# A change to a kernel

A Trainium2 kernel in Tile for eight cores. Each change is traced through the code before it is run; then its result is given, and at the end why.

## The inputs

From the reference program:

~~~python
kernel_name = 'mk_adaln_d1_jaxref_r4_a360af'
~~~

The reference program's inputs, by name, type and shape, before any split over the cores:

~~~text
L0_attn_x: bfloat16 [4, 1024, 512]
L0_attn_w_qkv: bfloat16 [1536, 512]
L0_attn_w_proj: bfloat16 [512, 512]
L0_attn_b_proj: bfloat16 [512]
L0_ffn_gate_w: bfloat16 [8, 512]
L0_ffn_router_bias: bfloat16 [8]
L0_ffn_W1: bfloat16 [8, 512, 352]
L0_ffn_W3: bfloat16 [8, 512, 352]
L0_ffn_W2: bfloat16 [8, 352, 512]
L0_ffn_sw1: bfloat16 [704, 512]
L0_ffn_sw3: bfloat16 [704, 512]
L0_ffn_sw2: bfloat16 [512, 704]
L0_c: bfloat16 [4, 512]
L0_wmod: bfloat16 [512, 3072]
~~~

## The kernel

This version passes the check below.

~~~python
from concourse import mybir
import concourse.bass as bass
from concourse.kernels.custom_comms.operand import get_peer_info
from concourse.libnrt import ArmIdentity, PhysicalAddress, TRN2_NUM_CORES_PER_NODE, logical_to_physical_core_id
ACT = mybir.ActivationFunctionType
ALU = mybir.AluOpType
ET = mybir.EngineType
BF = mybir.dt.bfloat16
F32 = mybir.dt.float32
F32R = mybir.dt.float32r
U32 = mybir.dt.uint32
def input_shard_spec():
    return {
        "L0_attn_x": (("core_a", "core_b"), "hbm", None),
        "L0_c": (("core_a", "core_b"), None),
    }
def bass_arm(k):
    return ArmIdentity(k, n=TRN2_NUM_CORES_PER_NODE)
def root_of(arm):
    return PhysicalAddress.from_phys(logical_to_physical_core_id(arm.logical - arm.logical % 8, arm.node_id_4), node_id=arm.node_id_4)
def kernel(tc, ins, outs):
    nc = tc.nc
    out = outs[0][:, :, :].rearrange("b n c -> (b n) c")
    x_in = ins["L0_attn_x"][0]
    GROUPS = [list(range(8))]
    with (
        tc.sbuf_pool(name="wp", bufs=1) as wp,
        tc.sbuf_pool(name="act", bufs=1) as ap,
        tc.psum_pool(name="ps", bufs=1) as ps,
        tc.manual_schedule(engines={ET.PE, ET.Pool, ET.DVE, ET.Activation}),
    ):
        def mm(shape=(128, 512), dt=F32):
            return ps.tile(list(shape), dt, name="mm", tag="mm", bufs=4)
        def tp(shape, dt):
            return ps.tile(list(shape), dt, name="tp", tag="tp", bufs=2)
        def sm(shape):
            return ps.tile(list(shape), F32, name="sm", tag="sm", bufs=2)
        x = ap.tile([128, 4, 512], BF, name="x", tag="x")
        nc.sync.dma_start(out=x[:], in_=x_in.rearrange("(t p) c -> p t c", p=128))
        cc = ap.tile([128, 4], BF, name="cc")
        nc.scalar.dma_start(out=cc[:], in_=ins["L0_c"][0].rearrange("(k p) -> p k", p=128), allow_slow_non_contiguous=True)
        wq_n = ap.tile([128, 12, 512], BF, name="wq_n", tag="t24")
        wmod = ap.tile([128, 4, 3072], BF, name="wmod", tag="wmod")
        wpj_n = ap.tile([128, 4, 512], BF, name="wpj_n", tag="wpj_n")
        wq_v = ins["L0_attn_w_qkv"][:, :].rearrange("(o p) c -> p o c", p=128)
        wmod_v = ins["L0_wmod"][:, :].rearrange("(k p) n -> p k n", p=128)
        nc.sync.dma_start(out=wq_n[:, 4:8], in_=wq_v[:, 4:8])
        nc.scalar.dma_start(out=wmod[:, :, 0:1024], in_=wmod_v[:, :, 0:1024])
        nc.sync.dma_start(out=wq_n[:, 8:12], in_=wq_v[:, 8:12])
        nc.scalar.dma_start(out=wq_n[:, 0:4], in_=wq_v[:, 0:4])
        nc.sync.dma_start(out=wpj_n[:], in_=ins["L0_attn_w_proj"][:, :].rearrange("(o p) c -> p o c", p=128))
        bp1 = ap.tile([1, 512], BF, name="bp1")
        nc.sync.dma_start(out=bp1[:], in_=ins["L0_attn_b_proj"][:].rearrange("(o c) -> o c", o=1))
        nc.sync.dma_start(out=wmod[:, :, 1024:1536], in_=wmod_v[:, :, 1024:1536])
        rbB = ap.tile([128, 8], BF, name="rbB")
        nc.sync.dma_start(out=rbB[:], in_=ins["L0_ffn_router_bias"][:].partition_broadcast(128))
        gw_n = ap.tile([8, 512], BF, name="gw_n")
        nc.sync.dma_start(out=gw_n[:], in_=ins["L0_ffn_gate_w"][:, :])
        nc.sync.dma_start(out=wmod[:, :, 1536:3072], in_=wmod_v[:, :, 1536:3072])
        sw2_n = ap.tile([128, 4, 704], BF, name="sw2_n", tag="hs")
        nc.sync.dma_start(out=sw2_n[:], in_=ins["L0_ffn_sw2"][:, :].rearrange("(o p) c -> p o c", p=128))
        idf = wp.tile([128, 128], F32, name="idf")
        nc.gpsimd.memset(idf[:], 0.0)
        nc.gpsimd.affine_select(out=idf[:], in_=idf[:], compare_op=ALU.not_equal, fill=1.0, base=0,
                                pattern=[[-1, 128]], channel_multiplier=1)
        idb = wp.tile([128, 128], BF, name="idb")
        nc.gpsimd.tensor_copy(idb[:], idf[:])
        iota8 = wp.tile([128, 8], F32, name="iota8")
        nc.gpsimd.iota(iota8[:], pattern=[[1, 8]], base=0, channel_multiplier=0, allow_small_or_imprecise_dtypes=True)
        oneb = wp.tile([128, 128], BF, name="oneb")
        nc.gpsimd.memset(oneb[:], 1.0)
        ltri = wp.tile([128, 128], BF, name="ltri")
        nc.gpsimd.affine_select(out=ltri[:], in_=oneb[:], compare_op=ALU.is_gt, fill=0.0, base=0,
                                pattern=[[1, 128]], channel_multiplier=-1)
        one8 = wp.tile([128, 8], F32, name="one8")
        nc.gpsimd.memset(one8[:], 1.0)
        mhalf = wp.tile([128, 1], F32, name="mhalf")
        nc.gpsimd.memset(mhalf[:], -0.5)
        warm = ap.tile([128, 1], F32, name="warm")
        nc.scalar.activation(warm[:], mhalf[:], ACT.Silu)
        zsc = ap.tile([128, 4, 1536], BF, name="zsc")
        cs = ap.tile([128, 4], F32, name="cs")
        nc.scalar.activation(cs[:], cc[:], ACT.Silu)
        def ln_stats(src, name):
            st = ap.tile([128, 4, 6], F32, name=name + "st")
            mv = ap.tile([128, 4, 2], F32, name=name + "mv")
            rs = ap.tile([128, 4], F32, name=name + "rs")
            nm = ap.tile([128, 4], F32, name=name + "nm")
            return st, mv, rs, nm
        def ln_a(src, bufs, t):
            st, mv, rs, nm = bufs
            nc.vector.bn_stats(st[:, t, :], src)
            nc.vector.bn_aggr(mv[:, t, :], st[:, t, :])
            nc.vector.tensor_scalar_add(mv[:, t, 1:2], mv[:, t, 1:2], 1e-5)
            nc.gpsimd.tensor_tensor(rs[:, t:t + 1], mv[:, t, 1:2], mhalf[:], ALU.pow)
        def ln_b(src, dst, bufs, t):
            st, mv, rs, nm = bufs
            nc.vector.scalar_tensor_tensor(nm[:, t:t + 1], mv[:, t, 0:1], -1.0, rs[:, t:t + 1], ALU.mult, ALU.mult)
            nc.scalar.activation(dst[:, t, :], src, ACT.Identity, bias=nm[:, t:t + 1], scale=rs[:, t:t + 1])
        z1 = ap.tile([128, 4, 512], F32, name="z1", tag="z")
        b1 = ln_stats(x, "l1")
        st1, mv1, rs1, nm1 = b1
        for t in range(4):
            nc.vector.bn_stats(st1[:, t, :], x[:, t, :])
            nc.vector.bn_aggr(mv1[:, t, :], st1[:, t, :])
        nc.vector.tensor_scalar_add(mv1[:, :, 1], mv1[:, :, 1], 1e-5)
        nc.gpsimd.tensor_tensor(rs1[:], mv1[:, :, 1], mhalf[:].to_broadcast([128, 4]), ALU.pow)
        nc.gpsimd.memset(zsc[:, :, 1024:1536], 0.0)
        def keep_warm(n, pf=None):
            pf = mm() if pf is None else pf
            for _ in range(n):
                nc.tensor.matmul(pf[:, 0:128], oneb[:], idb[:], start=True, stop=True)
        wqT = ap.tile([128, 4, 1536], F32R, name="wqT", tag="wqT")
        flip = [0]
        def evac(dst, src):
            flip[0] ^= 1
            if flip[0]:
                nc.vector.tensor_copy(dst, src)
            else:
                nc.scalar.copy(dst, src)
        def trans_w(nat, nblk, dst, tail=None):
            sizes = [128] * nblk
            if tail:
                sizes[-1] = tail
            for k in range(4):
                for b0 in range(0, nblk, 8):
                    bl = list(range(b0, min(b0 + 8, nblk)))
                    pt = tp([128, 1024], BF)
                    n = 0
                    for b in bl:
                        s = sizes[b]
                        nc.tensor.transpose(pt[:, n:n + s], nat[0:s, b, k * 128:(k + 1) * 128], idb[0:s, 0:s])
                        n += s
                    nc.scalar.copy(dst[:, k, b0 * 128:b0 * 128 + n], pt[:, 0:n])
        def trans_q(j):
            for k in range(4):
                pt = mm((128, 512), BF)
                for o in range(4):
                    nc.tensor.transpose(pt[:, o * 128:(o + 1) * 128], wq_n[:, 4 * j + o, k * 128:(k + 1) * 128], idb[:])
                evac(wqT[:, k, j * 512:(j + 1) * 512], pt[:])
        keep_warm(24)
        trans_q(1)
        keep_warm(12)
        chl = ap.tile([128, 4, 2], BF, name="chl")
        nc.vector.tensor_copy(chl[:, :, 0], cs[:])
        nc.vector.tensor_tensor(chl[:, :, 1], cs[:], chl[:, :, 0], ALU.subtract)
        nc.vector.scalar_tensor_tensor(nm1[:], mv1[:, :, 0], -1.0, rs1[:], ALU.mult, ALU.mult)
        for t in range(4):
            if t % 2:
                nc.vector.tensor_scalar(z1[:, t, :], x[:, t, :], rs1[:, t:t + 1], nm1[:, t:t + 1], ALU.mult, ALU.add)
            else:
                nc.scalar.activation(z1[:, t, :], x[:, t, :], ACT.Identity, bias=nm1[:, t:t + 1], scale=rs1[:, t:t + 1])
        modc = ap.tile([128, 5, 4], F32, name="modc")
        pms = ap.tile([128, 5, 4, 2], F32, name="pms")
        def mods_mm(lo, hi, cp):
            pm = sm([128, 5, 4, 2])
            for i in range(lo, hi):
                j = (0, 1, 3, 4, 5)[i]
                for m in range(4):
                    for k in range(4):
                        nc.tensor.matmul(pm[:, i, m, :], wmod[:, k, j * 512 + m * 128:j * 512 + (m + 1) * 128],
                                         chl[:, k, :], start=k == 0, stop=k == 3)
            cp(pms[:, lo:hi], pm[:, lo:hi])
        def mods_fin(lo, hi):
            nc.vector.tensor_tensor(modc[:, lo:hi], pms[:, lo:hi, :, 0], pms[:, lo:hi, :, 1], ALU.add)
            for i in (1, 3):
                if lo <= i < hi:
                    nc.vector.tensor_scalar_add(modc[:, i, :], modc[:, i, :], 1.0)
        mods_mm(0, 2, nc.vector.tensor_copy)
        mods_fin(0, 2)
        hT = ap.tile([128, 4, 512], F32R, name="hT", tag="tC")
        for k in range(4):
            pt = mm()
            for t in range(4):
                nc.tensor.transpose(pt[:, t * 128:(t + 1) * 128], z1[:, t, k * 128:(k + 1) * 128], idf[:])
            if k % 2:
                nc.vector.tensor_scalar(hT[:, k, :], pt[:], modc[:, 1, k:k + 1], modc[:, 0, k:k + 1], ALU.mult, ALU.add)
            else:
                nc.scalar.activation(hT[:, k, :], pt[:], ACT.Identity, bias=modc[:, 0, k:k + 1], scale=modc[:, 1, k:k + 1])
        trans_q(2)
        self_f = ap.tile([48, 4, 4, 32], F32, name="self_f", tag="w2k", bufs=2)
        nc.gpsimd.memset(self_f[:], 0.0)
        for b0 in (0, 32):
            nc.gpsimd.affine_select(out=self_f[:], in_=self_f[:], compare_op=ALU.not_equal, fill=1.0, base=-b0,
                                    pattern=[[-4, 4], [-1, 4], [0, 32]], channel_multiplier=1)
        selr = wp.tile([48, 4, 128], F32R, name="selr")
        nc.vector.tensor_copy(selr[:], self_f[:].rearrange("r c h i -> r c (h i)"))
        rdr = ap.tile([48, 512], F32R, name="rdr", tag="rdr")
        nc.vector.memset(rdr[:].bitcast(F32), 0.0)
        crep = ap.tile([128, 4, 2, 128], BF, name="crep", tag="c2k")
        nc.vector.tensor_copy(crep[:], chl[:].unsqueeze(3).to_broadcast([128, 4, 2, 128]))
        ks = ap.tile([128, 4, 512], F32R, name="ks", tag="tA")
        ksa = ap.tile([128, 512], F32, name="ksa", tag="w2k", bufs=2)
        ksr = ap.tile([128, 512], F32R, name="ksr", tag="w2k", bufs=2)
        vs = ap.tile([128, 4, 512], F32R, name="vs", tag="tB")
        for t in range(4):
            pk = mm()
            for k in range(4):
                nc.tensor.matmul(pk[:], hT[:, k, t * 128:(t + 1) * 128], wqT[:, k, 512:1024], start=k == 0, stop=k == 3)
            nc.vector.tensor_relu(ks[:, t, :], pk[:])
            if t:
                nc.gpsimd.tensor_tensor(ksr[:] if t == 3 else ksa[:], ksa[:] if t > 1 else ks[:, 0, :], ks[:, t, :], ALU.add)
            pv = mm()
            for k in range(4):
                nc.tensor.matmul(pv[:], hT[:, k, t * 128:(t + 1) * 128], wqT[:, k, 1024:1536], start=k == 0, stop=k == 3)
            nc.scalar.copy(vs[:, t, :], pv[:])
        onesr = ap.tile([128, 128], F32R, name="onesr")
        nc.vector.tensor_copy(onesr[:], oneb[:])
        pay = ap.tile([128, 4, 34], F32, name="pay")
        pvk = mm()
        pks = sm([128, 4, 2])
        for c in range(4):
            cs_ = slice(c * 128, (c + 1) * 128)
            for t in range(4):
                nc.tensor.matmul(pvk[:, cs_], vs[:, t, cs_], ks[:, t, cs_], start=t == 0, stop=t == 3)
        for c in range(4):
            nc.tensor.matmul(pks[:, c, :], ksr[:, c * 128:(c + 1) * 128], onesr[:, 0:2], start=True, stop=True)
        pvk4 = pvk[:].rearrange("p (c q) -> p c q", c=4)
        for h in range(4):
            r = slice(32 * h, 32 * h + 32)
            nc.vector.tensor_copy(pay[r, :, 0:32], pvk4[r, :, r])
        nc.vector.tensor_copy(pay[:, :, 32:34], pks[:])
        every = ap.tile([128, 8, 136], F32, name="every", tag="every")
        with tc.collective(replica_groups=GROUPS, shared_outs=[every[:]], sems=1) as cl:
            (rs_,) = cl.sems
            inc = cl.remote_dma_broadcast_einops(every[:], pay[:].rearrange("p c f -> p (c f)"), remote_sem=rs_, repeat="R p f -> S p R f")
            cl.wait_inc(rs_, inc, acquire=[every[:]])
        BDf = ap.tile([128, 4, 128], F32, name="BDf", tag="tA")
        nc.gpsimd.memset(BDf[:], 0.0)
        KSf = ap.tile([128, 64], F32, name="KSf")
        nc.gpsimd.memset(KSf[:], 0.0)
        pg = mm()
        n = 0
        for k in range(4):
            for s in range(2):
                nc.tensor.matmul(pg[:], crep[:, k, s, :], wmod[:, k, 1024:1536], start=n == 0, stop=n == 7)
                n += 1
        gg = wp.tile([128, 512], F32, name="gg")
        mag = ap.tile([128, 512], F32, name="mag", tag="w2k", bufs=2)
        sg = ap.tile([128, 512], F32, name="sg", tag="w2k", bufs=2)
        nc.scalar.copy(gg[:], pg[:])
        nc.vector.tensor_scalar(mag[:], gg[:], 0.25, 0.25, ALU.max, ALU.subtract)
        nc.vector.tensor_scalar(sg[:], gg[:], 0.0, 0.5, ALU.is_ge, ALU.mult)
        nc.vector.tensor_scalar(gg[:], gg[:], -0.25, None, ALU.min)
        nc.gpsimd.tensor_tensor(mag[:], mag[:], sg[:], ALU.add)
        nc.gpsimd.tensor_tensor(gg[:], gg[:], mag[:], ALU.add)
        trans_q(0)
        mods_mm(2, 5, nc.scalar.copy)
        BD = ap.tile([128, 4, 128], F32R, name="BD", tag="c2k")
        KS = ap.tile([128, 64], F32R, name="KS")
        ev = every[:].rearrange("p r (c f) -> p r c f", c=4)
        tot = ap.tile([128, 4, 34], F32, name="tot")
        both = ap.tile([128, 2, 136], F32, name="both")
        pid = nc.vector.partition_id()
        pb = nc.vector.snap((pid // 2) * 2, min_val=0, max_val=6)
        nc.vector.tensor_copy(both[:], every[:, bass.ds(pb, 2), :])
        nc.vector.tensor_tensor(tot[:].rearrange("p c f -> p (c f)"), both[:, 0, :], both[:, 1, :], ALU.add)
        for h in range(4):
            r = slice(32 * h, 32 * h + 32)
            nc.vector.tensor_copy(BDf[r, :, r], tot[r, :, 0:32])
            nc.vector.tensor_copy(KSf[r, h:64:20], tot[r, :, 32])
        nc.vector.tensor_copy(KS[:], KSf[:])
        nc.vector.tensor_copy(BD[:], BDf[:])
        qT = ap.tile([128, 4, 512], F32R, name="qT", tag="tD")
        for o in range(4):
            pq = mm()
            for k in range(4):
                nc.tensor.matmul(pq[:], wqT[:, k, o * 128:(o + 1) * 128], hT[:, k, :], start=k == 0, stop=k == 3)
            nc.scalar.activation(qT[:, o, :], pq[:], ACT.Relu)
        wpT = ap.tile([128, 4, 512], F32R, name="wpT", tag="z")
        trans_w(wpj_n, 4, wpT)
        x2 = ap.tile([128, 4, 512], F32, name="x2", tag="tC")
        gab = ap.tile([1, 512], F32R, name="gab", tag="w2k", bufs=2)
        nc.gpsimd.tensor_tensor(gab[:], gg[0:1, :], bp1[:], ALU.mult)
        gT = wp.tile([128, 4, 8], BF, name="gT")
        pgt = tp([128, 32], BF)
        for k in range(4):
            nc.tensor.transpose(pgt[:, k * 8:(k + 1) * 8], gw_n[:, k * 128:(k + 1) * 128], idb[0:8, 0:8])
        nc.vector.tensor_copy(gT[:], pgt[:].rearrange("p (k e) -> p k e", k=4))
        s13 = ap.tile([128, 2, 4, 704], BF, name="s13", tag="s13")
        s1T, s3T = s13[:, 0], s13[:, 1]
        swn = ap.tile([128, 12, 512], BF, name="swn", tag="t24")
        for i, nme in enumerate(("sw1", "sw3")):
            src = ins["L0_ffn_" + nme]
            nc.sync.dma_start(out=swn[:, 6 * i:6 * i + 5, :], in_=src[0:640, :].rearrange("(o p) c -> p o c", p=128))
            nc.sync.dma_start(out=swn[0:64, 6 * i + 5, :], in_=src[640:704, :])
        s2T = wp.tile([128, 6, 512], BF, name="s2T")
        def sw_group(g, cp):
            pt = ps.tile([128, 704], BF, name="sm", tag="sm", bufs=2)
            if g < 8:
                for b in range(6):
                    n = 128 if b < 5 else 64
                    nc.tensor.transpose(pt[:, b * 128:b * 128 + n], swn[0:n, 6 * (g // 4) + b, (g % 4) * 128:(g % 4 + 1) * 128], idb[0:n, 0:n])
                cp(s13[:, g // 4, g % 4, :], pt[:])
            else:
                f = g - 8
                w = 128 if f < 5 else 64
                for o in range(4):
                    nc.tensor.transpose(pt[0:w, o * 128:(o + 1) * 128], sw2_n[:, o, f * 128:f * 128 + w], idb[:])
                cp(s2T[0:w, f, :], pt[0:w, 0:512])
        W1f = ap.tile([128, 8 * 1408 + 32], BF, name="W1f", tag="wmod")
        W1 = W1f[:, 0:8 * 1408].rearrange("p (e k h) -> p e k h", e=8, k=4)
        W3f = wp.tile([128, 8 * 1408 + 32], BF, name="W3f")
        W3 = W3f[:, 0:8 * 1408].rearrange("p (e k h) -> p e k h", e=8, k=4)
        W2 = ap.tile([128, 8, 3, 512], BF, name="W2", tag="wqT")
        for e in range(8):
            nc.sync.dma_start(out=W1[:, e], in_=ins["L0_ffn_W1"][e].rearrange("(k p) h -> p k h", p=128))
            nc.sync.dma_start(out=W3[:, e], in_=ins["L0_ffn_W3"][e].rearrange("(k p) h -> p k h", p=128))
            nc.sync.dma_start(out=W2[:, e, 0:2, :], in_=ins["L0_ffn_W2"][e, 0:256, :].rearrange("(k p) h -> p k h", p=128))
            nc.sync.dma_start(out=W2[0:96, e, 2, :], in_=ins["L0_ffn_W2"][e, 256:352, :])
        nc.gpsimd.memset(W2[96:128, :, 2, :], 0.0)
        pdt = sm([16, 512])
        for c in range(4):
            nc.tensor.matmul(pdt[:], KS[:, c * 16:(c + 1) * 16], qT[:, c, :], start=c == 0, stop=c == 3)
        dts = ap.tile([16, 512], F32, name="dts", tag="w2k", bufs=2)
        nc.scalar.copy(dts[:], pdt[:])
        M = ap.tile([128, 4, 512], F32R, name="M", tag="tA")
        pMs = []
        for c in range(4):
            pM = mm()
            nc.tensor.matmul(pM[:], BD[:, c, :], wpT[:, c, :], start=True, stop=True)
            pMs.append(pM)
        pden = sm([128, 4, 16])
        for t in range(4):
            nc.tensor.transpose(pden[:, t, :], dts[:, t * 128:(t + 1) * 128], idf[0:16, 0:16])
        rden = ap.tile([128, 4, 16], F32, name="rden")
        nc.vector.tensor_scalar_add(rden[:], pden[:], 1e-15)
        nc.vector.reciprocal(rden[:], rden[:])
        mtmp = ap.tile([128, 2, 512], F32, name="mtmp", tag="hl")
        for c in (2, 3):
            nc.scalar.copy(mtmp[:, c - 2, :], pMs[c][:])
            nc.gpsimd.tensor_tensor(M[:, c, :], mtmp[:, c - 2, :], gg[:], ALU.mult)
        for c in (0, 1):
            nc.vector.tensor_tensor(M[:, c, :], pMs[c][:], gg[:], ALU.mult)
        sw_group(0, nc.scalar.copy)
        prd = tp([16, 512], F32)
        for t in range(4):
            nc.tensor.transpose(prd[:, t * 128:(t + 1) * 128], rden[:, t, :], idf[:])
        nc.scalar.copy(rdr[0:16, :], prd[:])
        nc.vector.tensor_tensor(rdr[32:48, :], prd[:], rdr[0:16, :], ALU.subtract)
        sw_group(1, nc.scalar.copy)
        sw_group(2, nc.scalar.copy)
        sw_group(3, nc.scalar.copy)
        qn = ap.tile([128, 4, 512], F32R, name="qn", tag="tB")
        for c in range(4):
            pB = mm()
            nc.tensor.matmul(pB[:], selr[:, c, :], rdr[:], start=True, stop=True)
            if c:
                nc.vector.tensor_tensor(qn[:, c, :], pB[:], qT[:, c, :], ALU.mult)
            else:
                qtmp = ap.tile([128, 512], F32, name="qtmp", tag="w2k", bufs=2)
                nc.scalar.copy(qtmp[:], pB[:])
                nc.gpsimd.tensor_tensor(qn[:, c, :], qtmp[:], qT[:, c, :], ALU.mult)
        for g in (4, 5):
            sw_group(g, nc.scalar.copy)
        mods_fin(2, 5)
        gbc = wp.tile([128, 4], F32, name="gbc")
        gbt = ap.tile([128, 2, 4], F32, name="gbt")
        nc.vector.tensor_scalar(gbt[:, 0, :], modc[:, 4, :], -1.0, 0.25, ALU.mult, ALU.max)
        nc.vector.tensor_tensor(gbt[:, 0, :], modc[:, 4, :], gbt[:, 0, :], ALU.max)
        nc.vector.tensor_scalar(gbt[:, 1, :], modc[:, 4, :], 0.0, 2.0, ALU.is_ge, ALU.mult)
        nc.vector.scalar_tensor_tensor(gbc[:], gbt[:, 1, :], 1.0, gbt[:, 0, :], ALU.subtract, ALU.mult)
        for o in range(4):
            nc.scalar.activation(sw2_n[:, o, :], sw2_n[:, o, :], ACT.Copy, scale=gbc[:, o:o + 1])
        z2 = ap.tile([128, 4, 512], F32, name="z2", tag="z")
        b2 = ln_stats(x2, "l2")
        z2b = ap.tile([128, 4, 512], BF, name="z2b", tag="every")
        hh = ap.tile([128, 4, 512], BF, name="hh")
        hl = ap.tile([128, 4, 512], BF, name="hl", tag="hl")
        pas = []
        plg = sm([128, 4, 8])
        def attn(t):
            pa = mm()
            pas.append(pa)
            nc.tensor.matmul(pa[:], idb[:], x[:, t, :], start=True, stop=False)
            nc.tensor.matmul(pa[:], onesr[0:1, :], gab[:], start=False, stop=False)
            for c in (1, 2, 3, 0):
                nc.tensor.matmul(pa[:], qn[:, c, t * 128:(t + 1) * 128], M[:, c, :], start=False, stop=c == 0)
            ln_a(pa[:], b2, t)
        def transposed(t):
            pt = tp([128, 4, 128], F32) if t != 2 else sm([128, 4, 128])
            for k in range(4):
                nc.tensor.transpose(pt[:, k, :], z2[:, t, k * 128:(k + 1) * 128], idf[:])
            hm = ap.tile([128, 4, 128], F32, name="hm", tag="c2k" if t == 2 else "w2k", bufs=1 if t == 2 else 2)
            ts = slice(t * 128, (t + 1) * 128)
            for k in range(4):
                if t == 2:
                    nc.vector.tensor_scalar(hm[:, k, :], pt[:, k, :], modc[:, 3, k:k + 1], modc[:, 2, k:k + 1], ALU.mult, ALU.add)
                else:
                    nc.scalar.activation(hm[:, k, :], pt[:, k, :], ACT.Identity, bias=modc[:, 2, k:k + 1], scale=modc[:, 3, k:k + 1])
            eng = nc.vector if t > 1 else nc.gpsimd
            eng.tensor_copy(hh[:, :, ts], hm[:])
            eng.tensor_tensor(hl[:, :, ts], hm[:], hh[:, :, ts], ALU.subtract)
        def logits(t):
            n = 0
            for src in (hh, hl):
                for k in range(4):
                    nc.tensor.matmul(plg[:, t, :], src[:, k, t * 128:(t + 1) * 128], gT[:, k, :], start=n == 0, stop=n == 7)
                    n += 1
        def norm(t):
            nc.vector.tensor_scalar(z2[:, t, :], pas[t][:], b2[1][:, t, 0:1], b2[2][:, t:t + 1], ALU.subtract, ALU.mult)
        iota_s = ap.tile([128, 1024], mybir.dt.float16, name="iota_s", tag="rdr")
        nc.gpsimd.iota(iota_s[:], pattern=[[1, 1024]], base=0, channel_multiplier=0, allow_small_or_imprecise_dtypes=True)
        attn(0)
        attn(1)
        norm(0)
        attn(2)
        norm(1)
        nc.scalar.copy(x2[:, 0, :], pas[0][:])
        attn(3)
        norm(2)
        norm(3)
        nc.scalar.copy(x2[:, 1, :], pas[1][:])
        transposed(0)
        transposed(1)
        pf_ = mm()
        keep_warm(8, pf_)
        transposed(2)
        keep_warm(7, pf_)
        transposed(3)
        logits(0)
        keep_warm(20, pf_)
        sw_group(6, nc.scalar.copy)
        sw_group(7, nc.scalar.copy)
        nc.scalar.copy(x2[:, 2, :], pas[2][:])
        for t in (1, 2, 3):
            logits(t)
        nc.gpsimd.memset(W1f[:, 8 * 1408:], 0.0)
        nc.gpsimd.memset(W3f[:, 8 * 1408:], 0.0)
        sc = ap.tile([128, 4, 8], F32, name="sc")
        nc.scalar.activation(sc[:], plg[:], ACT.Tanh, scale=0.5)
        for t in range(4):
            nc.gpsimd.tensor_copy(z2b[:, t, :], z2[:, t, :])
        nc.scalar.copy(x2[:, 3, :], pas[3][:])
        for g in (8, 9, 10):
            sw_group(g, nc.scalar.copy)
        nc.vector.tensor_scalar(sc[:], sc[:], 0.5, 0.5, ALU.mult, ALU.add)
        sel = ap.tile([128, 4, 8], F32, name="sel")
        nc.vector.tensor_tensor(sel[:], sc[:], rbB[:].unsqueeze(1).to_broadcast([128, 4, 8]), ALU.add)
        mx = ap.tile([128, 4, 8], F32, name="mx")
        mi = ap.tile([128, 4, 8], U32, name="mi")
        for t in range(4):
            nc.vector.max(mx[:, t, :], sel[:, t, :])
            nc.vector.max_index(mi[:, t, :], mx[:, t, :], sel[:, t, :])
        mif = ap.tile([128, 4, 2], F32, name="mif")
        nc.vector.tensor_copy(mif[:], mi[:, :, 0:2])
        io = iota8[:].unsqueeze(1).to_broadcast([128, 4, 8])
        M12 = ap.tile([128, 2, 4, 8], F32, name="M12")
        for j in range(2):
            nc.vector.tensor_tensor(M12[:, j], io, mif[:, :, j:j + 1].to_broadcast([128, 4, 8]), ALU.is_equal)
        maskb = ap.tile([128, 4, 8], BF, name="maskb")
        nc.vector.tensor_tensor(maskb[:], M12[:, 0], M12[:, 1], ALU.add)
        keep_warm(14, pf_)
        prk = sm([128, 5, 8])
        for t in range(4):
            for j in range(t):
                nc.tensor.matmul(prk[:, t, :], oneb[:], maskb[:, j, :], start=j == 0, stop=False)
            nc.tensor.matmul(prk[:, t, :], ltri[:], maskb[:, t, :], start=t == 0, stop=True)
        for t in range(4):
            nc.tensor.matmul(prk[:, 4, :], oneb[:], maskb[:, t, :], start=t == 0, stop=t == 3)
        for g in (11, 12, 13):
            sw_group(g, nc.scalar.copy)
        hs = ap.tile([128, 6, 512], BF, name="hs", tag="hs")
        def glu(dst, w, lh1, lh3, eng):
            pa_, pb_ = mm(), mm()
            for k in range(4):
                nc.tensor.matmul(pa_[0:w, :], lh1(k), hh[:, k, :], start=k == 0, stop=k == 3)
            for k in range(4):
                nc.tensor.matmul(pb_[0:w, :], lh3(k), hh[:, k, :], start=k == 0, stop=k == 3)
            sl_ = ap.tile([128, 512], BF, name="sl_", bufs=2)
            nc.scalar.activation(sl_[0:w, :], pa_[0:w, :], ACT.Silu)
            if eng is nc.gpsimd:
                sb_ = ap.tile([128, 512], BF, name="sb_", tag="w2k", bufs=2)
                nc.scalar.copy(sb_[0:w, :], pb_[0:w, :])
                eng.tensor_tensor(dst, sb_[0:w, :], sl_[0:w, :], ALU.mult)
            else:
                eng.tensor_tensor(dst, pb_[0:w, :], sl_[0:w, :], ALU.mult)
        def shared_up(f):
            w = 128 if f < 5 else 64
            glu(hs[0:w, f, :], w, lambda k: s1T[:, k, f * 128:f * 128 + w], lambda k: s3T[:, k, f * 128:f * 128 + w],
                nc.gpsimd if f < 2 else nc.vector)
        shared_up(0)
        rk = ap.tile([128, 5, 8], F32, name="rk")
        nc.vector.tensor_copy(rk[:], prk[:])
        cum = ap.tile([128, 8], F32, name="cum")
        nc.vector.tensor_tensor_scan(cum[:], one8[:], rk[:, 4, :], 0.0, ALU.mult, ALU.add)
        nc.vector.tensor_tensor(cum[:], cum[:], rk[:, 4, :], ALU.subtract)
        cnt = ap.tile([1, 2, 8], mybir.dt.int32, name="cnt")
        nc.vector.tensor_scalar_max(cnt[:, 0, :], rk[0:1, 4, :], 1.0)
        nc.vector.tensor_copy(cnt[:, 1, :], cum[0:1, :])
        pe_ = ap.tile([128, 4, 8], F32, name="pe_")
        nc.vector.tensor_tensor(pe_[:], rk[:, 0:4, :], cum[:].unsqueeze(1).to_broadcast([128, 4, 8]), ALU.add)
        t12 = ap.tile([128, 2, 4, 8], F32, name="t12")
        nc.vector.tensor_tensor(t12[:], M12[:], pe_[:].unsqueeze(1).to_broadcast([128, 2, 4, 8]), ALU.mult)
        posf = ap.tile([128, 2, 4], F32, name="posf")
        nc.vector.tensor_reduce(posf[:], t12[:], mybir.AxisListType.X, ALU.add)
        oh = [ap.tile([128, 4, 1024], BF, name=f"oh{j}", tag=("tA", "tB")[j]) for j in range(2)]
        ohs = ap.tile([128, 4, 1024], BF, name="ohs", tag="z")
        with tc.high_priority():
            for t in range(4):
                for j in range(2):
                    nc.vector.tensor_scalar(oh[j][:, t, :], iota_s[:], posf[:, j, t:t + 1], None, ALU.is_equal)
                (nc.vector if t % 2 else nc.gpsimd).tensor_tensor(ohs[:, t, :], oh[0][:, t, :], oh[1][:, t, :], ALU.add)
        gt = ap.tile([128, 2, 4], F32, name="gt")
        nc.vector.tensor_tensor(t12[:], M12[:], sc[:].unsqueeze(1).to_broadcast([128, 2, 4, 8]), ALU.mult)
        nc.vector.tensor_reduce(gt[:], t12[:], mybir.AxisListType.X, ALU.add)
        gs = ap.tile([128, 4], F32, name="gs")
        nc.vector.tensor_tensor(gs[:], gt[:, 0, :], gt[:, 1, :], ALU.add)
        nc.vector.tensor_scalar_max(gs[:], gs[:], 1e-12)
        nc.vector.reciprocal(gs[:], gs[:])
        gtb = ap.tile([128, 2, 4], F32, name="gtb")
        nc.vector.tensor_tensor(gtb[:], gt[:], gs[:].unsqueeze(1).to_broadcast([128, 2, 4]), ALU.mult)
        def gated(t):
            nc.vector.tensor_scalar(oh[0][:, t, :], oh[0][:, t, :], gtb[:, 0, t:t + 1], None, ALU.mult)
            nc.vector.scalar_tensor_tensor(oh[1][:, t, :], oh[1][:, t, :], gtb[:, 1, t:t + 1], oh[0][:, t, :], ALU.mult, ALU.add)
        pe_sh = []
        def load_extent(eng, e):
            c = eng.value_load(cnt[0:1, 0, e:e + 1], min_val=1, max_val=512)
            reg = eng.shape_register(e)
            eng.move_shape([reg], [[(1, c)]])
            return reg
        act_sh, dst_ = [], [0]
        shared_up(1)
        for e in range(3):
            act_sh.append(load_extent(nc.scalar, e))
        glt = ap.tile([128, 6, 3, 512], BF, name="glt", tag="t24")
        nc.gpsimd.memset(glt[:, 0:4], 0.0)
        gated(0)
        for hf in range(2):
            pts = [mm() for _ in range(4)]
            for e in range(4 * hf, 4 * hf + 4):
                pe_sh.append(load_extent(nc.tensor, e))
            for t in range(4):
                for k in range(4):
                    nc.tensor.matmul(pts[k][:], z2b[:, t, k * 128:(k + 1) * 128],
                                     ohs[:, t, hf * 512:(hf + 1) * 512], start=t == 0, stop=t == 3)
            for k in range(4):
                dst = zsc[:, k, hf * 512:(hf + 1) * 512]
                if k % 2:
                    nc.vector.tensor_scalar(dst, pts[k][:], modc[:, 3, k:k + 1], modc[:, 2, k:k + 1], ALU.mult, ALU.add)
                else:
                    nc.scalar.activation(dst, pts[k][:], ACT.Identity, bias=modc[:, 2, k:k + 1], scale=modc[:, 3, k:k + 1])
            if hf == 0:
                gated(1)
                gated(2)
        yE = ap.tile([128, 2, 4, 512], BF, name="yE", tag="tD")
        nc.gpsimd.memset(yE[:], 0.0)
        ysc = ap.tile([128, 4, 1536], BF, name="ysc", tag="s13")
        wins = [ap.tile([128, 4, 512], BF, name="win0", tag="x"), ap.tile([128, 4, 512], BF, name="win1", tag="wpj_n")]
        gst = [nc.gpsimd.value_load(cnt[0:1, 1, e:e + 1], min_val=0, max_val=1024) for e in range(6)]
        if True:
            def window(e):
                nc.vector.tensor_copy(wins[e % 2][:], zsc[:, :, bass.ds(dst_[e], 512)])
            def mult(e, f=slice(0, 3)):
                nc.vector.tensor_tensor(glt[:, 4 + e % 2, f], glt[:, e % 2, f], glt[:, 2 + e % 2, f], ALU.mult)
            def up(e):
                win = wins[e % 2] if e else zsc
                for f in range(3):
                    w = 128 if f < 2 else 96
                    pa_, pb_ = mm(), mm()
                    for p_, Wf in ((pa_, W1f), (pb_, W3f)):
                        for k in range(4):
                            o = e * 1408 + k * 352 + f * 128
                            nc.tensor.matmul(p_[:].shape_from_register(pe_sh[e]), Wf[:, o:o + 128],
                                             win[:, k, 0:512].shape_from_register(pe_sh[e]), start=k == 0, stop=k == 3)
                    nc.scalar.activation(glt[0:w, e % 2, f, :].shape_from_register(act_sh[e]),
                                         pa_[0:w, :].shape_from_register(act_sh[e]), ACT.Silu)
                    nc.scalar.activation(glt[0:w, 2 + e % 2, f, :].shape_from_register(act_sh[e]),
                                         pb_[0:w, :].shape_from_register(act_sh[e]), ACT.Copy)
                    if e == 7:
                        mult(7, slice(f, f + 1))
            def down(e):
                for d in range(4):
                    py = tp([128, 512], F32) if d < 2 else sm([128, 512])
                    for f in range(3):
                        nc.tensor.matmul(py[:].shape_from_register(pe_sh[e]), W2[:, e, f, d * 128:(d + 1) * 128],
                                         glt[:, 4 + e % 2, f, :].shape_from_register(pe_sh[e]), start=f == 0, stop=f == 2)
                    nc.scalar.activation(yE[:, e % 2, d, :].shape_from_register(act_sh[e]),
                                         py[:].shape_from_register(act_sh[e]), ACT.Copy, scale=gbc[:, d:d + 1])
                    if e == 7:
                        nc.vector.tensor_copy(ysc[:, d, bass.ds(dst_[e], 512)], yE[:, e % 2, d])
                if e < 6:
                    nc.gpsimd.tensor_copy(ysc[:, :, bass.ds(gst[e], 512)], yE[:, e % 2])
                elif e == 6:
                    nc.vector.tensor_copy(ysc[:, :, bass.ds(dst_[e], 512)], yE[:, e % 2])
            def shared_down(t):
                pd = mm()
                for f in range(6):
                    w = 128 if f < 5 else 64
                    nc.tensor.matmul(pd[:], hs[0:w, f, t * 128:(t + 1) * 128], s2T[0:w, f, :], start=f == 0, stop=f == 5)
                nc.vector.tensor_tensor(x2[:, t, :], pd[:], x2[:, t, :], ALU.add)
            def oh_block(e):
                pt = mm((128, 512), BF)
                for t in range(4):
                    nc.tensor.transpose(pt[:, t * 128:(t + 1) * 128], oh[1][:, t, e * 128:(e + 1) * 128], idb[:])
                nc.vector.tensor_copy(ohT[:, e, :], pt[:])
            def extents(e):
                act_sh.append(load_extent(nc.scalar, e))
                dst_.append(nc.vector.value_load(cnt[0:1, 1, e:e + 1], min_val=0, max_val=1024))
            dst_.append(nc.vector.value_load(cnt[0:1, 1, 1:2], min_val=0, max_val=1024))
            window(1)
            dst_.append(nc.vector.value_load(cnt[0:1, 1, 2:3], min_val=0, max_val=1024))
            up(0)
            mult(0)
            window(2)
            gated(3)
            shared_up(2)
            shared_up(3)
            extents(3)
            up(1)
            shared_up(4)
            shared_up(5)
            ohT = ap.tile([128, 8, 512], BF, name="ohT", tag="tA")
            extents(4)
            down(0)
            for e in range(2, 8):
                if e < 7:
                    up(e)
                    if e + 3 < 8:
                        extents(e + 3)
                    mult(e - 1)
                    window(e + 1)
                else:
                    mult(6)
                    up(7)
                down(e - 1)
                oh_block(e - 2)
                if e > 2 and e < 7:
                    shared_down(e - 3)
            down(7)
            oh_block(6)
            oh_block(7)
        yrow = ap.tile([128, 8, 512], BF, name="yrow", tag="tB")
        def y_rows(i):
            pt = ps.tile([128, 512], BF, name="yt", tag=("tp", "tp", "sm", "sm", "mm", "mm", "tp", "sm")[i], bufs=(2, 2, 2, 2, 4, 4, 2, 2)[i])
            for d in range(4):
                nc.tensor.transpose(pt[:, d * 128:(d + 1) * 128], ysc[:, d, i * 128:(i + 1) * 128], idb[:])
            if i % 5 in (0, 2, 4):
                nc.vector.tensor_copy(yrow[:, i, :], pt[:])
            else:
                nc.scalar.copy(yrow[:, i, :], pt[:])
        pts = [mm()]
        def combine(t, i):
            nc.tensor.matmul(pts[t][:], ohT[:, i, t * 128:(t + 1) * 128], yrow[:, i, :], start=i == 0, stop=i == 7)
        for i in range(4):
            y_rows(i)
        for i in range(8):
            if i < 4:
                y_rows(i + 4)
            combine(0, i)
        y = ap.tile([128, 4, 512], BF, name="y", tag="hl")
        ov = out.rearrange("(r t p) c -> t p r c", r=8, t=4)
        fin = [ap.tile([128, 2, 8, 512], BF, name=f"fin{t}", tag=("wmod", "wqT")[t]) for t in range(2)]
        peers = {}
        for k in range(TRN2_NUM_CORES_PER_NODE):
            me = bass_arm(k)
            peers[k] = (me.logical % 8, get_peer_info(me.pa, root_of(me)))
        with tc.collective(replica_groups=GROUPS, shared_outs=[fin[0][:], fin[1][:]], sems=8) as cl:
            for t in range(4):
                if t:
                    pts.append(mm())
                    for i in range(8):
                        combine(t, i)
                nc.vector.tensor_tensor(y[:, t, :], pts[t][:], x2[:, t, :], ALU.add)
            cl.wait_entry_barrier(synchronizes=[fin[0][:], fin[1][:]])
            for arm in tc.SwitchCoreId([ET.Pool, ET.SP, ET.Activation], n=TRN2_NUM_CORES_PER_NODE):
                rank, _ = peers[int(arm)]
                base = arm.logical - rank
                if rank:
                    _, peer = peers[int(arm)]
                    for t in range(4):
                        cl.remote_dma(fin[t // 2][:, t % 2, rank], y[:, t, :], remote_sem=cl.sems[2 * t + rank // 4],
                                      pid=peer.peer_pid, routing_id=peer.peer_routing_id, dma_engine_mask=peer.peer_dma_mask)
                else:
                    tot = [0, 0]
                    for k, (r, i) in peers.items():
                        if r and bass_arm(k).logical - r == base:
                            tot[r // 4] += i.peer_dma_mask.bit_count()
                    for t in range(4):
                        (nc.sync, nc.scalar)[t % 2].dma_start(out=ov[t][:, 0], in_=y[:, t, :])
                        for g, q in enumerate((nc.sync, nc.scalar)):
                            r = slice(max(1, 4 * g), 4 * g + 4)
                            cl.wait_inc(cl.sems[2 * t + g], tot[g], acquire=[fin[t // 2][:, t % 2, r]])
                            q.dma_start(out=ov[t][:, r], in_=fin[t // 2][:, t % 2, r])
~~~

## The check

Each version is built for the chip and then run in the instruction-level simulator with its race detector on. The run must end, and the outputs must be finite and agree with the reference within bounds. A version can fail by a data race, a semaphore race, a deadlock, NaN or inf, wrong values, a read of memory that it has not written, or a refusal by the build. The simulator fills memory that was never written with NaN and refuses most reads of bytes that still belong to an earlier tile. Tile gives a tile its slot at its first write; tiles of one tag take their slots in the order in which the code first writes them, while other ready work may be reordered; a deadlock over slots is found when the kernel is built. The race detector takes semaphore waits and drains, with what follows from them, as order. Queue order serves between TensorE's matmuls and transposes, except in the row-tile case below; on another engine it does not order a compute instruction's write after an earlier compute instruction's read, whatever the distance. It also counts as data races, when nothing orders them, two engines on one PSUM bank and 32-partition quadrant, reads included; two matmuls from different row tiles of one tiling mode into one bank and quadrant; and two Pool instructions in which different Q7 cores both read or both write the same 16 partitions, the cores being counted from each operand's start partition. A wait on an engine's compute instruction covers its earlier compute instructions. Most reads of SBUF or PSUM bytes last written under another tensor's name are refused, padding included.

## Change 1, to the kernel above

~~~diff
--- before.py
+++ after.py
@@ -432,35 +432,9 @@
         for t in range(4):
             nc.gpsimd.tensor_copy(z2b[:, t, :], z2[:, t, :])
         nc.scalar.copy(x2[:, 3, :], pas[3][:])
-        for g in (8, 9, 10):
-            sw_group(g, nc.scalar.copy)
-        nc.vector.tensor_scalar(sc[:], sc[:], 0.5, 0.5, ALU.mult, ALU.add)
-        sel = ap.tile([128, 4, 8], F32, name="sel")
-        nc.vector.tensor_tensor(sel[:], sc[:], rbB[:].unsqueeze(1).to_broadcast([128, 4, 8]), ALU.add)
-        mx = ap.tile([128, 4, 8], F32, name="mx")
-        mi = ap.tile([128, 4, 8], U32, name="mi")
-        for t in range(4):
-            nc.vector.max(mx[:, t, :], sel[:, t, :])
-            nc.vector.max_index(mi[:, t, :], mx[:, t, :], sel[:, t, :])
-        mif = ap.tile([128, 4, 2], F32, name="mif")
-        nc.vector.tensor_copy(mif[:], mi[:, :, 0:2])
-        io = iota8[:].unsqueeze(1).to_broadcast([128, 4, 8])
-        M12 = ap.tile([128, 2, 4, 8], F32, name="M12")
-        for j in range(2):
-            nc.vector.tensor_tensor(M12[:, j], io, mif[:, :, j:j + 1].to_broadcast([128, 4, 8]), ALU.is_equal)
-        maskb = ap.tile([128, 4, 8], BF, name="maskb")
-        nc.vector.tensor_tensor(maskb[:], M12[:, 0], M12[:, 1], ALU.add)
-        keep_warm(14, pf_)
-        prk = sm([128, 5, 8])
-        for t in range(4):
-            for j in range(t):
-                nc.tensor.matmul(prk[:, t, :], oneb[:], maskb[:, j, :], start=j == 0, stop=False)
-            nc.tensor.matmul(prk[:, t, :], ltri[:], maskb[:, t, :], start=t == 0, stop=True)
-        for t in range(4):
-            nc.tensor.matmul(prk[:, 4, :], oneb[:], maskb[:, t, :], start=t == 0, stop=t == 3)
-        for g in (11, 12, 13):
-            sw_group(g, nc.scalar.copy)
-        hs = ap.tile([128, 6, 512], BF, name="hs", tag="hs")
+        glt = ap.tile([128, 6, 3, 512], BF, name="glt", tag="t24")
+        nc.gpsimd.memset(glt[:, 0:4], 0.0)
+        hs = ap.tile([128, 6, 512], BF, name="hs")
         def glu(dst, w, lh1, lh3, eng):
             pa_, pb_ = mm(), mm()
             for k in range(4):
@@ -478,8 +452,40 @@
         def shared_up(f):
             w = 128 if f < 5 else 64
             glu(hs[0:w, f, :], w, lambda k: s1T[:, k, f * 128:f * 128 + w], lambda k: s3T[:, k, f * 128:f * 128 + w],
-                nc.gpsimd if f < 2 else nc.vector)
+                nc.gpsimd if f < 4 else nc.vector)
         shared_up(0)
+        nc.vector.tensor_scalar(sc[:], sc[:], 0.5, 0.5, ALU.mult, ALU.add)
+        sel = ap.tile([128, 4, 8], F32, name="sel")
+        nc.vector.tensor_tensor(sel[:], sc[:], rbB[:].unsqueeze(1).to_broadcast([128, 4, 8]), ALU.add)
+        mx = ap.tile([128, 4, 8], F32, name="mx")
+        mi = ap.tile([128, 4, 8], U32, name="mi")
+        for t in range(4):
+            nc.vector.max(mx[:, t, :], sel[:, t, :])
+            nc.vector.max_index(mi[:, t, :], mx[:, t, :], sel[:, t, :])
+        mif = ap.tile([128, 4, 2], F32, name="mif")
+        nc.vector.tensor_copy(mif[:], mi[:, :, 0:2])
+        io = iota8[:].unsqueeze(1).to_broadcast([128, 4, 8])
+        M12 = ap.tile([128, 2, 4, 8], F32, name="M12")
+        for j in range(2):
+            nc.vector.tensor_tensor(M12[:, j], io, mif[:, :, j:j + 1].to_broadcast([128, 4, 8]), ALU.is_equal)
+        maskb = ap.tile([128, 4, 8], BF, name="maskb")
+        nc.vector.tensor_tensor(maskb[:], M12[:, 0], M12[:, 1], ALU.add)
+        prk = sm([128, 5, 8])
+        for t in range(4):
+            for j in range(t):
+                nc.tensor.matmul(prk[:, t, :], oneb[:], maskb[:, j, :], start=j == 0, stop=False)
+            nc.tensor.matmul(prk[:, t, :], ltri[:], maskb[:, t, :], start=t == 0, stop=True)
+        for t in range(4):
+            nc.tensor.matmul(prk[:, 4, :], oneb[:], maskb[:, t, :], start=t == 0, stop=t == 3)
+        shared_up(1)
+        yE = ap.tile([128, 2, 4, 512], BF, name="yE", tag="tD")
+        nc.gpsimd.memset(yE[:], 0.0)
+        for g in (8, 9, 10):
+            sw_group(g, nc.scalar.copy)
+        shared_up(2)
+        for g in (11, 12, 13):
+            sw_group(g, nc.scalar.copy)
+        shared_up(3)
         rk = ap.tile([128, 5, 8], F32, name="rk")
         nc.vector.tensor_copy(rk[:], prk[:])
         cum = ap.tile([128, 8], F32, name="cum")
@@ -500,7 +506,7 @@
             for t in range(4):
                 for j in range(2):
                     nc.vector.tensor_scalar(oh[j][:, t, :], iota_s[:], posf[:, j, t:t + 1], None, ALU.is_equal)
-                (nc.vector if t % 2 else nc.gpsimd).tensor_tensor(ohs[:, t, :], oh[0][:, t, :], oh[1][:, t, :], ALU.add)
+                nc.vector.tensor_tensor(ohs[:, t, :], oh[0][:, t, :], oh[1][:, t, :], ALU.add)
         gt = ap.tile([128, 2, 4], F32, name="gt")
         nc.vector.tensor_tensor(t12[:], M12[:], sc[:].unsqueeze(1).to_broadcast([128, 2, 4, 8]), ALU.mult)
         nc.vector.tensor_reduce(gt[:], t12[:], mybir.AxisListType.X, ALU.add)
@@ -520,11 +526,8 @@
             eng.move_shape([reg], [[(1, c)]])
             return reg
         act_sh, dst_ = [], [0]
-        shared_up(1)
         for e in range(3):
             act_sh.append(load_extent(nc.scalar, e))
-        glt = ap.tile([128, 6, 3, 512], BF, name="glt", tag="t24")
-        nc.gpsimd.memset(glt[:, 0:4], 0.0)
         gated(0)
         for hf in range(2):
             pts = [mm() for _ in range(4)]
@@ -543,8 +546,6 @@
             if hf == 0:
                 gated(1)
                 gated(2)
-        yE = ap.tile([128, 2, 4, 512], BF, name="yE", tag="tD")
-        nc.gpsimd.memset(yE[:], 0.0)
         ysc = ap.tile([128, 4, 1536], BF, name="ysc", tag="s13")
         wins = [ap.tile([128, 4, 512], BF, name="win0", tag="x"), ap.tile([128, 4, 512], BF, name="win1", tag="wpj_n")]
         gst = [nc.gpsimd.value_load(cnt[0:1, 1, e:e + 1], min_val=0, max_val=1024) for e in range(6)]
@@ -604,11 +605,9 @@
             mult(0)
             window(2)
             gated(3)
-            shared_up(2)
-            shared_up(3)
+            shared_up(4)
             extents(3)
             up(1)
-            shared_up(4)
             shared_up(5)
             ohT = ap.tile([128, 8, 512], BF, name="ohT", tag="tA")
             extents(4)
~~~

### Trace

1. Hunks in order.
 - Hunk 1 removes `sw_group` 8–13 and the router block from their place, with `keep_warm(14, pf_)`. It brings forward `glt` (tag `t24`) and its Pool memset, and drops `tag="hs"` from `hs`.
 - Hunk 2 sends `shared_up` f < 4 to Pool (`sb_`, tag `w2k`). After `shared_up(0)` it places the router, `shared_up(1)`, the `yE` memset (tag `tD`), groups 8–10, `shared_up(2)`, groups 11–13 and `shared_up(3)`.
 - Hunk 3 puts all `ohs` adds on DVE.
 - Hunks 4 and 5 delete the old `shared_up(1)`, `glt` and `yE` places.
 - Hunk 6 removes `shared_up(2)` and `(3)` from the expert part and moves `(4)` before `extents(3)`.

2. Does the early `glt` overwrite live `swn`? In `sw_group`, only `g < 8` reads `swn`, and groups 6 and 7 stand before the memset. Groups 8–13 read `sw2_n`. Pool waits for the PE transposes of group 7, which do not need this memset. Closed.

3. Does the early `yE` memset meet live `qT` (tag `tD`)? Readers of `qT` are the `pdt` matmuls and the `qn` multiplies, all earlier. Previous owner done, closed. Slots 0–3 of `glt` are still zeroed before `up(0)`.

4. Hunk 3: both inputs `oh[0]`, `oh[1]` are SBUF bf16, as is `ohs`; DVE writes and reads them with Tile's waits. The Pool multiply for f = 2, 3 reads `sb_` and `sl_`, both SBUF, so no PSUM operand reaches Pool. For those f, w = 128. Legal.

5. Which slot does `hs` use now? `hs = ap.tile([128, 6, 512], BF, name="hs")` has no tag. A tile without a tag takes the variable's name as its tag, and that is `hs` whether variable or `name` counts. `sl_` (no tag, `bufs=2`) relies on the same sharing. `sw2_n` is declared with `tag="hs"`, and the pool has `bufs=1`. So deleting the argument leaves both tiles in one slot: `sw2_n` (4·704·2 = 5632 bytes), then `hs` (6·512·2 = 6144 bytes).

6. Who reads `sw2_n` last? Groups 8–13: `nc.tensor.transpose(pt[0:w, ...], sw2_n[:, o, ...], idb[:])`. Before, all six stood ahead of `shared_up(0)`. Now the first write of `hs` is Pool's `eng.tensor_tensor(dst, sb_[0:w, :], sl_[0:w, :], ALU.mult)` in `shared_up(0)`, ahead of all six. That write must wait for the transposes of group 13. Is this only a delay, or a circle?

7. Run the queues in code order, since `manual_schedule` names PE, Pool, DVE and Activation.
 - Pool: stops at the multiply for f = 0, waiting for group 13.
 - ACT: `shared_up(0)` writes `sl_` slot 0 and one `w2k` slot; `shared_up(1)` writes the other of each; groups 8–10 are copied. `shared_up(2)` then needs a third `sl_`; slot 0 is still to be read by the stopped Pool multiply. ACT stops at that Silu.
 - PE: the matmuls of f = 0, 1 and 2 take `mm` pairs; ACT frees the first two pairs and PE gets through f = 2. Groups 11 and 12 can at best take the two `sm` slots. Group 13 needs a third `sm` tile, so group 11 must be evacuated by `nc.scalar.copy`, which stands behind ACT's stopped Silu.

8. The circle: Pool f = 0 multiply → PE group 13 → ACT copy of group 11 → ACT Silu f = 2 → Pool f = 0 multiply. Could DVE break it? DVE's `rk` copy frees `prk`'s `sm` slot, but still only two slots exist for 11, 12 and 13. No extra slot appears.

9. If the default tag were instead unique, what of space? Large tags alone: `wp` about 34,300 bytes; `ap` with `wmod` 24576, `wqT` 24576, `t24` 18432, `zsc` and `s13` 12288 each, five 8192 tags and the rest comes to about 178,000. That is near 212,600, against roughly 208 KiB (212,992) usable, as the Trainium skill's SBUF page gives it. Another 5632 bytes would exceed it. That reading would mean a refusal, so it gives no pass either.

10. Remaining: the `prk` matmuls keep their order and bank, and `shared_up(4)` and `(5)` still precede `shared_down`. Nothing further.

11. Forecast: the certain fault on the stated tag rule is the slot cycle around tag `hs`, to be found when the kernel is built, before any value is computed. A space refusal ranks second, only under another tag rule.

Verdict before the run: it deadlocks (chance of passing: 5 in 100).

### Result

The version deadlocked.

~~~text
concourse.bass_interp.DeadlockException: Deadlock detected!
Tile hs_963 (needed by I-978, InstTensorTensor from kernel.py::449) is waiting for a slot of tag 'hs' (without tag= or offset=, a tile's tag is its name) of pool 'act' (bufs=1); all of that tag's slots are held by sw2_n_125.
Tile sl__1059 (needed by I-1060, InstActivation from kernel.py::445) is waiting for a slot of tag 'sl_' (without tag= or offset=, a tile's tag is its name) of pool 'act' (bufs=2); all of that tag's slots are held by sl__1024, sl__974.
Tile sm_1076 (needed by I-1077, InstMatmult from kernel.py::299) is waiting for a slot of tag 'sm' (without tag= or offset=, a tile's tag is its name) of pool 'ps' (bufs=2); all of that tag's slots are held by sm_1064, sm_1070.
If the tiles on a line above must be live at the same time, raise bufs= for their tag or give some of them another tag.
Core 0, ins I-1028, InstTensorTensor from kernel.py::449 deadlocked waiting for instruction I-978, InstTensorTensor from kernel.py::449 to start in instruction I-1028
Core 0, ins I-1030, InstMemset from kernel.py::482 deadlocked waiting for instruction I-1028, InstTensorTensor from kernel.py::449 to start in instruction I-1030
Core 0, ins I-1062, InstTensorCopy from kernel.py::448 deadlocked waiting for instruction I-1060, InstActivation from kernel.py::445 to start in instruction I-1062
Core 0, ins I-1063, InstTensorTensor from kernel.py::449 deadlocked waiting for instruction I-1062, InstTensorCopy from kernel.py::448 to complete in instruction I-1063
Core 0, ins I-1063, InstTensorTensor from kernel.py::449 deadlocked waiting for instruction I-1060, InstActivation from kernel.py::445 to complete in instruction I-1063
Core 0, ins I-1063, InstTensorTensor from kernel.py::449 deadlocked waiting for instruction I-1030, InstMemset from kernel.py::482 to start in instruction I-1063
[cut]
~~~

## Trying a fix

Steps 5 to 8 already found this fault: `hs_963` waits for `sw2_n_125`, `sl__1059` is the third `sl_` (f = 2), and `sm_1076` waits behind `sm_1064` and `sm_1070`. Renaming costs space (step 9), so `sw2_n` can sit in bytes still idle until group 13: those of `zsc`, whose zeroing moves behind it.

~~~diff
--- before.py
+++ after.py
@@ -58,5 +58,5 @@
         nc.sync.dma_start(out=gw_n[:], in_=ins["L0_ffn_gate_w"][:, :])
         nc.sync.dma_start(out=wmod[:, :, 1536:3072], in_=wmod_v[:, :, 1536:3072])
-        sw2_n = ap.tile([128, 4, 704], BF, name="sw2_n", tag="hs")
+        sw2_n = ap.tile([128, 4, 704], BF, name="sw2_n", tag="zsc")
         nc.sync.dma_start(out=sw2_n[:], in_=ins["L0_ffn_sw2"][:, :].rearrange("(o p) c -> p o c", p=128))
         idf = wp.tile([128, 128], F32, name="idf")
@@ -106,5 +106,4 @@
         nc.vector.tensor_scalar_add(mv1[:, :, 1], mv1[:, :, 1], 1e-5)
         nc.gpsimd.tensor_tensor(rs1[:], mv1[:, :, 1], mhalf[:].to_broadcast([128, 4]), ALU.pow)
-        nc.gpsimd.memset(zsc[:, :, 1024:1536], 0.0)
         def keep_warm(n, pf=None):
             pf = mm() if pf is None else pf
@@ -487,4 +486,5 @@
             sw_group(g, nc.scalar.copy)
         shared_up(3)
+        nc.gpsimd.memset(zsc[:, :, 1024:1536], 0.0)
         rk = ap.tile([128, 5, 8], F32, name="rk")
         nc.vector.tensor_copy(rk[:], prk[:])
~~~

`hs` gets its slot at once, so Pool's multiplies free `sl_` and ACT reaches the copies of groups 11 to 13. `sw2_n` (5632 bytes) fits in the 12288 of `zsc`, and the total stays near 212,500 bytes. The moved memset waits only for group 13's transposes, queued earlier on PE, and still precedes every window. The risk left is a later fault in the reordered part that the deadlock hid. Chance of passing: 84 in 100.

The patched version passed the check.

The run confirms that the patch cures the fault for the check: every line of the change stays, and it was not run on a chip. It gives up the early zeroing of `zsc[:, :, 1024:1536]`, which now queues on Pool behind the multiply of `shared_up(3)`. The forecast's "waits only for group 13's transposes" is too narrow: the memset waits for every earlier use of `sw2_n`, of which those transposes are the last.

## Why change 1 failed

The deciding rule comes from the message itself: without `tag=` or `offset=` a tile's tag is its name. Deleting `tag="hs"` therefore changed nothing about the slot. What protected these lines before the change was their order: every `sw_group` from 8 to 13, the last readers of `sw2_n`, stood before `shared_up(0)`, the first write of `hs`.

On a chip. The build stops while the instructions are being ordered, so no program exists and nothing reaches a chip.

The trace in hindsight. The forecast was right. Steps 5 to 8 decided it, and the three tile lines of the message bear them out. Step 9's two rounded pool figures add up to about 212,300, and the printed tiles, each padded to 32 bytes, to about 212,500, not 212,600. This changes nothing, since another 5632 bytes would pass 212,992 either way. Its refusal rests on another tag rule, which the message rules out. The patched version passes with `hs` and `sw2_n` in slots of different tags and no slot added.

To carry over. When a change moves a tile's first write ahead of readers of another tile, check whether the two share a tag, a tile without `tag=` or `offset=` having its name as its tag, then follow each engine's queue for a circle through the slots.
